# A change to a kernel

A Trainium2 kernel in raw Bass. Each change is traced through the code before it is run; then its result is given, and at the end why.

## The inputs

From the reference program:

~~~python
kernel_name = 'mk_gnn_ffn_d1_gnn_r8_7d8d88'
~~~

The reference program's inputs, by name, type and shape:

~~~text
x: float32 [1250, 512]
src: int32 [40000]
dst: int32 [40000]
L0_gnn_W1: float32 [512, 16]
L0_gnn_b1: float32 [16]
L0_gnn_W2: float32 [16, 512]
L0_gnn_b2: float32 [512]
L0_ffn_Wr: float32 [512, 8]
L0_ffn_br: float32 [8]
L0_ffn_W1: float32 [8, 512, 256]
L0_ffn_b1: float32 [8, 256]
L0_ffn_W2: float32 [8, 256, 512]
L0_ffn_b2: float32 [8, 512]
~~~

## The kernel

This version passes the check below. Parts that the changes do not touch are left out, as marked.

~~~python
import concourse.bass as bass
from concourse import mybir
from contextlib import ExitStack
F32 = mybir.dt.float32
BF16 = mybir.dt.bfloat16
I16 = mybir.dt.int16
I32 = mybir.dt.int32
ALU = mybir.AluOpType
ACT = mybir.ActivationFunctionType
X = mybir.AxisListType.X
N = 1250
D = 512
P = 128
NT = 10
TAIL = N - (NT - 1) * P
NB, EL, KE = 160, 250, 125
NC = 2 * NB
WD = 20
MC = NT * WD
GB, NG = 4, NB // 4
RING = 3
XB = 44
PR = 5
WS = 40
NWS, MS = NT * P // WS, NT * WS
NE, HID = 8, 256
SLOTS = (N - NE) // P + NE
ROW = D + 4
NOBODY = 1 << 20
EPS = 1e-5
GH = 16
G48 = 3 * GH
WC = GH + 8
def program(nc, x, edges, dst, gW1, gb1, gW2, gb2, Wr, br, fW1, fb1, fW2, fb2, out):
    ctx = ExitStack()
    with ctx:
        def sb(name, shape, dt):
            return ctx.enter_context(nc.sbuf_tensor(name, shape, dt))
        def sem(name):
            return ctx.enter_context(nc.semaphore(name))
        routed = nc.dram_tensor("routed", [SLOTS * P, ROW], F32, kind="Internal").ap()
        xt = sb("xt", [P, NT, ROW], F32)
        w1 = sb("w1", [P, NE, 4, HID], F32)
        w2 = sb("w2", [P, NE, 2, D], F32)
        b1t = sb("b1t", [P, 2, NE], F32)
        b2f = sb("b2f", [P, NE, D], F32)
        ct = [sb(f"ct{i}", [P, NT, NT * P], BF16) for i in range(2)]
        oh = sb("oh", [KE, RING, GB, P, 2], BF16)
        mvr = sb("mv", [P, RING * GB * MC * 2], BF16)
        mv = mvr[0:KE, :].rearrange("p (n g k c) -> p n g k c", n=RING, g=GB, k=MC)
        ir2 = sb("ir2", [KE, P, 2], I16)
        im2 = sb("im2", [KE, MC, 2], I16)
        R16 = sb("R16", [KE, NC], I16)
        Q16 = sb("Q16", [KE, NC], I16)
        G16 = sb("G16", [KE, NC], I16)
        D16 = sb("D16", [KE, NC], I16)
        row = sb("row", [1, 2, NB], F32)
        wl = sb("wl", [1, 8], F32)
        baseI = sb("baseI", [1, NB], I32)
        badI = sb("badI", [1, 2], I32)
        vio = sb("vio", [P, NT + 1], F32)
        onesf = sb("onesf", [P, P], F32)
        identf = sb("identf", [P, P], F32)
# ... lines 64 to 68 left out
        w0 = sb("w0", [P, 4, WC], F32)
        wc = sb("wc", [P, 4, WC], F32)
        w2t = sb("w2t", [P, 4, G48 + 1], F32)
# ... lines 72 to 80 left out
        st = sb("st", [P, NT, 6], F32)
        ag = sb("ag", [P, NT, 2], F32)
# ... lines 83 to 97 left out
        xnT = sb("xnT", [P, 2, D], F32)
        xs5 = sb("xs5", [P, SLOTS - 12, ROW], F32)
        def cut(region, n, cursor):
            a = region[:, cursor[0]:cursor[0] + n]
            cursor[0] += n
            return a
# ... lines 104 to 108 left out
        hq = xs5[0:KE, :, :].rearrange("p j c -> p (j c)")[:, 0:NT * NC // 2].bitcast(BF16).rearrange("p (q c) -> p q c", q=NT)
# ... lines 110 to 113 left out
        mm = cut(c1, 4, at)[0:NB // 2, :].rearrange("p (a h) -> p a h", a=2)
        dg = cut(c1, 2 * NB, at)[0:NB // 2, :].rearrange("p (a b h) -> p a b h", a=2, h=2)
# ... lines 116 to 121 left out
        yb = cut(c0, 4 * D, at).rearrange("p (a d) -> p a d", a=4)
        tw = xs5[0:KE, 0, 0:MS].bitcast(I16).rearrange("p (k two) -> p k two", two=2)
        K16 = xs5[0:KE, 1, 0:NC // 2].bitcast(I16)
        mvs = mvr[0:KE, :].rearrange("p (n a k c) -> p n a k c", n=RING, a=2, k=MS)
        def xs(j):
            return xs12[:, j, :] if j < 12 else xs5[:, j - 12, :]
        PS = [ctx.enter_context(nc.psum_tensor(f"ps{i}", [P, 512], F32)) for i in range(8)]
        pH = PS[6][:, 0:NT * WC].rearrange("p (q f) -> p q f", q=NT)
        pCs = PS[6][:, 0:WC]
        pWz = PS[6][0:G48, 0:NE]
        pBz = PS[6][:, NE:2 * NE]
        pX = [PS[0], PS[1], PS[3], PS[7]]
        pZ = PS[7][:, 0:NT * GH].rearrange("p (q f) -> p q f", q=NT)
        pBnd = PS[7][:, 0:2 * NB]
        pOut = PS[7][:, 0:NT]
        pBad = PS[5][0:1, 0:1]
        pDeg = PS[3][:, 0:NT]
        pA = [PS[4], PS[5], PS[2]]
        def window(b):
            return PS[b % PR][:, 0:MC]
        def columns(b):
            return window(b).rearrange("p (q i) -> p q i", q=NT)
        ABLK = [(0, 512), (512, 1024), (1024, 1280)]
        pLg = PS[6][:, 0:NT * NE].rearrange("p (q e) -> p q e", q=NT)
        pRk = PS[7][:, 0:NT * NE].rearrange("p (q e) -> p q e", q=NT)
        pCn = PS[3][:, 0:NE]
        s_edge = sem("s_edge")
        s_x = [sem(f"s_xl{i}") for i in range(4)]
        s_gw = sem("s_gw")
        s_w1 = sem("s_w1")
        s_w2 = sem("s_w2")
        s_it = sem("s_it")
        s_init = sem("s_init")
        s_pad = sem("s_pad")
        s_cst = sem("s_cst")
        s_s48 = sem("s_s48")
        s_pl = sem("s_pl")
        s_dv = sem("s_dv")
        s_dg = sem("s_dg")
        s_bnd = sem("s_bnd")
        s_zc = sem("s_zc")
        s_base = sem("s_base")
        s_hq = sem("s_hq")
        s_bn = sem("s_bn")
        s_ba = sem("s_ba")
        s_nw = sem("s_nw")
        s_cs = sem("s_cs")
        s_w2t = sem("s_w2t")
        s_wc = sem("s_wc")
        s_wz = sem("s_wz")
        s_xr = sem("s_xr")
        s_ve = sem("s_ve")
        s_sq = sem("s_sq")
        s_xp = sem("s_xp")
        s_xe = sem("s_xe")
        s_h = sem("s_h")
        s_xb = sem("s_xb")
# ... lines 179 to 220 left out
        def chain(eng, s):
            n = [0]
            def link(ins):
                n[0] += 1
                ins.then_inc(s, 1)
                eng.wait_ge(s, n[0])
            return link
        def bad(eng, name):
            r = eng.alloc_register(name)
            eng.wait_ge(s_flag, 1)
            eng.load([r], badI[0:1, 0:1])
            return r
        def places(eng, regs, b):
            eng.load(regs, baseI[0:1, b:b + len(regs)])
            return [eng.snap(r, min_val=0, max_val=N - 1) for r in regs]
        @block.sync
        def _(eng):
            eng.dma_start(eI.rearrange("p a c two -> p (a c two)").bitcast(I32), edges.rearrange("p a c -> p (a c)")).then_inc(s_edge, 16)
            eng.dma_start(dI, dst.rearrange("(b e) -> b e", b=NB // 2)).then_inc(s_edge, 16)
            eng.dma_start(w0[:, :, 0:GH], gW1.rearrange("(k p) f -> p k f", p=P)).then_inc(s_gw, 16)
            eng.dma_start(b2g[:, :], gb2.rearrange("(a d) -> a d", a=1).broadcast_to([P, D])).then_inc(s_gw, 16)
            eng.dma_start(b1g[:, :], gb1.rearrange("(a d) -> a d", a=1).broadcast_to([P, GH])).then_inc(s_gw, 16)
            for i in range(3):
                eng.dma_start(w2g[i * GH:(i + 1) * GH, :], gW2).then_inc(s_gw, 16)
            eng.dma_start(w0[:, :, GH:WC], Wr.rearrange("(k p) e -> p k e", p=P)).then_inc(s_gw, 16)
            eng.dma_start(w2g[G48:G48 + 1, :], gb2.rearrange("(a d) -> a d", a=1)).then_inc(s_gw, 16)
            eng.dma_start(brb[:, :], br.rearrange("(a e) -> a e", a=1).broadcast_to([P, NE])).then_inc(s_gw, 16)
            for e in range(NE):
                eng.dma_start(w1[:, e, :, :], fW1[e].rearrange("(k p) h -> p k h", p=P)).then_inc(s_w1, 16)
            for e in range(NE):
                eng.dma_start(w2[:, e, :, :], fW2[e].rearrange("(k p) o -> p k o", p=P)).then_inc(s_w2, 16)
            eng.dma_start(b1t[:, :, :], fb1).then_inc(s_w2, 16)
            eng.dma_start(b2f[:, :, :], fb2.rearrange("(a e) o -> a e o", a=1).broadcast_to([P, NE, D])).then_inc(s_w2, 16)
            eng.wait_ge(s_it, 1)
            for j in range(SLOTS):
                eng.dma_start(routed[j * P:(j + 1) * P, :], initr[:, :]).then_inc(s_init, 16)
            eng.wait_ge(s_scat, 16 * NT)
            for j in range(SLOTS):
                eng.dma_start(xs(j), routed[j * P:(j + 1) * P, :]).then_inc(s_xs[j], 16)
            for i in range(4):
                eng.wait_ge(s_out[i], 16 * len(range(i, SLOTS, 4)))
        @block.gpsimd
        def _(eng):
            eng.memset(identf[:, :], 0.0).then_inc(s_pl, 1)
            eng.memset(onesf[:, :], 1.0).then_inc(s_pl, 1)
            eng.iota(ir2[:, :, :], [[1, P], [0, 2]], base=0, channel_multiplier=0).then_inc(s_cst, 1)
            eng.iota(im2[:, :, :], [[1, MC], [0, 2]], base=0, channel_multiplier=0).then_inc(s_cst, 1)
            eng.wait_ge(s_pl, 2)
            eng.affine_select(out=identf[:, :], in_=identf[:, :], compare_op=ALU.not_equal, fill=1.0,
                              base=0, pattern=[[-1, P]], channel_multiplier=1).then_inc(s_cst, 1)
            eng.memset(ct[0][:, 5:NT, :].rearrange("p q d -> p (q d)").bitcast(F32), 0.0).then_inc(s_zc, 1)
            eng.memset(initr[:, 0:D + 2], 0.0).then_inc(s_pl, 1)
            eng.memset(initr[:, D + 2:ROW].bitcast(I32), NOBODY).then_inc(s_it, 1)
            eng.memset(xt[:, :, D + 3:ROW], 0.0).then_inc(s_pl, 1)
            eng.memset(identb[:, :], 0.0).then_inc(s_pl, 1)
            eng.memset(onesb[:, :], 1.0).then_inc(s_pl, 1)
            eng.memset(zerob[:, :], 0.0).then_inc(s_pl, 1)
            eng.memset(s48[:, :], 0.0).then_inc(s_pl, 1)
            eng.memset(upper[:, :], 1.0).then_inc(s_pl, 1)
            eng.memset(valid[:, :], 1.0).then_inc(s_pl, 1)
            eng.wait_ge(s_pl, 10)
            eng.affine_select(out=identb[:, :], in_=identb[:, :], compare_op=ALU.not_equal, fill=1.0,
                              base=0, pattern=[[-1, P]], channel_multiplier=1).then_inc(s_cst, 1)
            eng.affine_select(out=upper[:, :], in_=upper[:, :], compare_op=ALU.is_gt, fill=0.0,
                              base=0, pattern=[[1, P]], channel_multiplier=-1).then_inc(s_cst, 1)
            eng.iota(iotae[:, :, :], [[0, NT], [1, NE]], base=0, channel_multiplier=0,
                     allow_small_or_imprecise_dtypes=True).then_inc(s_cst, 1)
            eng.iota(k128[:, :, :], [[0, NE], [P, NT]], base=0, channel_multiplier=0,
                     allow_small_or_imprecise_dtypes=True).then_inc(s_cst, 1)
            eng.iota(iotaj[:, :, :], [[1, SLOTS], [0, NE]], base=0, channel_multiplier=0,
                     allow_small_or_imprecise_dtypes=True).then_inc(s_cst, 1)
            eng.iota(xt[:, :, D + 2].bitcast(I32), [[P, NT]], base=0, channel_multiplier=1).then_inc(s_cst, 1)
            for i in range(3):
                eng.affine_select(out=s48[:, :], in_=s48[:, :], compare_op=ALU.not_equal, fill=1.0,
                                  base=-GH * i, pattern=[[-1, GH]], channel_multiplier=1).then_inc(s_s48, 1)
                eng.wait_ge(s_s48, i + 1)
            eng.affine_select(out=valid[:, :], in_=valid[:, :], compare_op=ALU.is_gt, fill=0.0,
                              base=N, pattern=[[-P, NT]], channel_multiplier=-1).then_inc(s_cst, 1)
            eng.wait_ge(s_gw, 16 * 9)
            for q in range(NT):
                eng.wait_ge(s_bn, q + 1)
                eng.wait_ge(s_xp, q + 1)
                eng.tensor_tensor(xt[:, q, 0:D], xt[:, q, 0:D], b2g[:, :], ALU.add).then_inc(s_xb, 1)
            eng.wait_ge(s_init, 16 * SLOTS)
            eng.wait_ge(s_st, 1)
            eng.wait_ge(s_pos, 1)
            for q in range(NT):
                r = N - q * P if q == NT - 1 else P
                eng.indirect_dma_start(
                    out=routed, out_offset=bass.IndirectOffsetOnAxis(ap=posi[0:r, q:q + 1], axis=0),
                    in_=xt[0:r, q, :], in_offset=None).then_inc(s_scat, 16)
            for j in range(SLOTS):
                eng.wait_ge(s_f2, j + 1)
                eng.indirect_dma_start(
                    out=out, out_offset=bass.IndirectOffsetOnAxis(ap=xs(j)[:, D + 2:D + 3].bitcast(I32), axis=0),
                    in_=yb[:, j % 4, :], in_offset=None, bounds_check=N - 1, oob_is_err=False).then_inc(s_out[j % 4], 16)
        @block.scalar
        def _(eng):
            eng.wait_ge(s_pad, 1)
            for i in range(3):
                eng.dma_start(xt[:, 3 * i:3 * i + 3, 0:D],
                              x[3 * i * P:(3 * i + 3) * P, :].rearrange("(q p) d -> p q d", p=P)).then_inc(s_x[i], 16)
            eng.dma_start(xt[0:N - 9 * P, 9, 0:D], x[9 * P:N, :]).then_inc(s_x[3], 16)
            def transposed(n):
                eng.wait_ge(s_xp, n + 1)
                if n >= 2:
                    eng.wait_ge(s_h, n - 1)
                eng.activation(xnT[:, n % 2, :], PS[5][:, :], ACT.Copy).then_inc(s_xe, 1)
            regs = [eng.alloc_register(f"act_b{i}") for i in range(8)]
            eng.wait_ge(s_zc, 2)
            eng.wait_ge(s_base, 1)
            for b in range(NB):
                if b % 8 == 0:
                    base = places(eng, regs, b)
                if b == GB * 5 + 1:
                    eng.wait_ge(s_cs, 2)
                    eng.activation(w2t[:, :, :], PS[5][:, 0:4 * (G48 + 1)].rearrange("p (k f) -> p k f", k=4), ACT.Copy).then_inc(s_w2t, 1)
                if b == GB * 16:
                    eng.wait_ge(s_ve, 1)
                    eng.activation(sm[:, 1, :], sm[:, 0, :], ACT.Sqrt).then_inc(s_sq, 1)
                if (b - XB) % 8 == 5 and 0 <= (b - XB) // 8 < NT:
                    transposed((b - XB) // 8)
                eng.wait_ge(s_blk, b + 1)
                eng.wait_ge(s_ev, b)
                eng.activation(ct[0][:, :, bass.ds(base[b % 8] + 1, WD - 1)], columns(b)[:, :, 1:WD], ACT.Copy).then_inc(s_ev, 1)
            eng.wait_ge(s_ve, 2)
            eng.activation(sm[:, 1, :], sm[:, 0, :], ACT.Sqrt).then_inc(s_sq, 1)
            with eng.If_ne(bad(eng, "act_bad"), 0):
                eng.wait_ge(s_sve, 1)
                eng.activation(sm[:, 1, :], sm[:, 0, :], ACT.Sqrt).then_inc(s_ssq, 1)
            for layer in range(2):
                for i, (a, b) in enumerate(ABLK):
                    eng.wait_ge(s_ag, 3 * layer + i + 1)
                    eng.activation(aggT[0:G48, a:b], pA[i][0:G48, 0:b - a], ACT.Copy).then_inc(s_age, 1)
            eng.wait_ge(s_ve, 3)
            eng.activation(sm[:, 1, :], sm[:, 0, :], ACT.Sqrt).then_inc(s_sq, 1)
            def routed_t(j):
                eng.wait_ge(s_ft, j + 1)
                if j >= 2:
                    eng.wait_ge(s_fh, j - 1)
                eng.activation(xnT[:, j % 2, :], PS[j % 2][:, :], ACT.Copy).then_inc(s_fx, 1)
            def relu(j):
                eng.wait_ge(s_fp, j + 1)
                if j >= 2:
                    eng.wait_ge(s_fy, j - 1)
                for m in range(2):
                    last = eng.activation(hT[:, j % 2, m * P:(m + 1) * P], PS[4 + j % 2][:, m * P:(m + 1) * P],
                                          ACT.Relu, bias=b1t[:, m, ex[j]])
                last.then_inc(s_fr, 1)
# ... lines 370 to 373 left out
            ex = [bass.ds(eng.snap(r, min_val=0, max_val=NE - 1), 1) for r in ereg]
            routed_t(0)
            for j in range(SLOTS + 1):
                if j >= 1:
                    relu(j - 1)
                if j + 1 < SLOTS:
                    routed_t(j + 1)
        @block.tensor
        def _(eng):
            eng.wait_ge(s_cst, 3)
            eng.wait_ge(s_dg, 1)
            eng.matmul(pBnd, onesf[0:NB // 2, :], dg.rearrange("p a b h -> p (a b h)"), start=True, stop=True).then_inc(s_bnd, 1)
            between = {}
            def weights(k):
                if k == 0:
                    eng.wait_ge(s_gw, 16 * 9)
                last = eng.matmul(pCs, onesf[:, :], w0[:, k, :], start=k == 0, stop=k == 3)
                if k == 3:
                    last.then_inc(s_cs, 1)
            def across(k):
                n = G48 + 1
                last = eng.transpose(PS[5][:, k * n:(k + 1) * n], w2g[:, k * P:(k + 1) * P], identf[0:n, 0:n])
                if k == 3:
                    last.then_inc(s_cs, 1)
            def shares(k):
                if k == 0:
                    eng.wait_ge(s_wc, 2)
                if k < 4:
                    eng.matmul(pWz, w2t[:, k, 0:G48], wc[:, k, GH:WC], start=k == 0, stop=k == 3)
                else:
                    last = eng.matmul(pBz, onesf[:, :], wb[:, k - 4, :], start=k == 4, stop=k == 7)
                    if k == 7:
                        last.then_inc(s_wz, 1)
            def turned(n, k):
                if k == 0:
                    if n % 3 == 0:
                        eng.wait_ge(s_x[n // 3], 16)
                    if n == 0:
                        eng.wait_ge(s_w2t, 1)
                        eng.wait_ge(s_pad, 1)
                    eng.wait_ge(s_xe, n)
                last = eng.transpose(PS[5][:, k * P:(k + 1) * P], xt[:, n, k * P:(k + 1) * P], identf[:, :])
                if k == 3:
                    last.then_inc(s_xp, 1)
            def times(n, k):
                if k == 0:
                    if n == 0:
                        eng.wait_ge(s_wc, 4)
                    eng.wait_ge(s_xe, n + 1)
                last = eng.matmul(pH[:, n, :], xnT[:, n % 2, k * P:(k + 1) * P], wc[:, k, :], start=k == 0, stop=k == 3)
                if k == 3:
                    last.then_inc(s_h, 1)
            for k in range(4):
                between[12 + k] = (weights, k)
                between[16 + k] = (across, k)
                for n in range(NT):
                    between[XB + 8 * n + k] = (turned, n, k)
                    between[XB + 8 * (n + 1) + 4 + k] = (times, n, k)
            for k in range(8):
                between[XB - 8 + k] = (shares, k)
            for g in range(NG):
                eng.wait_ge(s_gen, g + 1)
                if g == 0:
                    eng.wait_ge(s_hq, 1)
                for i in range(GB):
                    b = GB * g + i
                    if b >= PR:
                        eng.wait_ge(s_car, b - PR + 1)
                    for c in range(2):
                        last = eng.matmul(window(b), oh[:, g % RING, i, :, c], mv[:, g % RING, i, :, c],
                                          start=c == 0, stop=c == 1)
                    last.then_inc(s_blk, 1)
                    for c in range(2):
                        last = eng.matmul(pOut, oh[:, g % RING, i, :, c], hq[:, :, 2 * b + c],
                                          start=b == 0 and c == 0, stop=b == NB - 1 and c == 1)
                    if i == GB - 1:
                        last.then_inc(s_free, 1)
                    if b in between:
                        between[b][0](*between[b][1:])
            def degrees(cs):
                for k in range(NT):
                    for q in range(NT):
                        for c in cs:
                            last = eng.matmul(pDeg[:, k:k + 1], c[:, q, k * P:(k + 1) * P], onesb[:, 0:1],
                                              start=q == 0 and c is cs[0], stop=q == NT - 1 and c is cs[-1])
                return last
            eng.wait_ge(s_cst, 10)
            eng.wait_ge(s_ev, NB)
            eng.wait_ge(s_car, NB)
            degrees(ct[0:1]).then_inc(s_deg, 1)
            eng.wait_ge(s_vio, 1)
            eng.matmul(pBad, vio[:, NT:NT + 1], onesf[:, 0:1], start=True, stop=True).then_inc(s_bad, 1)
            flag = bad(eng, "pe_bad")
            with eng.If_ne(flag, 0):
                ps = PS[0]
                with eng.Fori(0, NWS) as t:
# ... lines 470 to 478 left out
                    eng.matmul(ps[:, 0:2], zerob[:, :], onesb[:, 0:2], start=False, stop=True,
                               skip_group_check=True).then_inc(s_swin, 1)
                eng.wait_ge(s_sc, 3 * NWS + 1)
                degrees(ct).then_inc(s_sdeg, 1)
            def aggregate(cs):
                for i, (a, b) in enumerate(ABLK):
                    o = pA[i][0:G48, 0:b - a]
                    for q in range(NT):
                        for c in cs:
                            eng.matmul(o, h3[:, q, :], c[:, q, a:b], start=q == 0 and c is cs[0], stop=False)
                    for k in range(a // P, b // P):
                        last = eng.matmul(pA[i][0:G48, k * P - a:(k + 1) * P - a], h3[:, k, :], identb[:, :],
                                          start=False, stop=k == b // P - 1)
                    last.then_inc(s_ag, 1)
# ... lines 493 to 516 left out
            eng.matmul(PS[7][:, 0:NT * NE], onesb[:, :], pre[:, 0, 7:17, :], start=False, stop=True)
            eng.matmul(pCn, onesb[:, :], pre[:, 0, 17, :], start=True, stop=True).then_inc(s_rk, 1)
            def feed(j):
                eng.wait_ge(s_f0, j + 1)
                if j >= 2:
                    eng.wait_ge(s_fx, j - 1)
                for k in range(4):
                    last = eng.transpose(PS[j % 2][:, k * P:(k + 1) * P], xn[:, j % 2, k * P:(k + 1) * P], identf[:, :])
                last.then_inc(s_ft, 1)
            def up(j):
                eng.wait_ge(s_fx, j + 1)
                if j >= 2:
                    eng.wait_ge(s_f1, j - 1)
                for k in range(4):
                    last = eng.matmul(PS[2 + j % 2][:, 0:HID], xnT[:, j % 2, k * P:(k + 1) * P], w1[:, ex[j], k, :],
                                      start=k == 0, stop=k == 3)
                last.then_inc(s_fh, 1)
            def turn(j):
                eng.wait_ge(s_f1, j + 1)
                if j >= 2:
                    eng.wait_ge(s_fr, j - 1)
                for k in range(2):
                    last = eng.transpose(PS[4 + j % 2][:, k * P:(k + 1) * P], hp[:, j % 2, k * P:(k + 1) * P], identf[:, :])
                last.then_inc(s_fp, 1)
            def down(j):
                eng.wait_ge(s_fr, j + 1)
                if j >= 2:
                    eng.wait_ge(s_f2, j - 1)
                for k in range(2):
                    last = eng.matmul(PS[6 + j % 2][:, :], hT[:, j % 2, k * P:(k + 1) * P], w2[:, ex[j], k, :],
                                      start=k == 0, stop=k == 1)
                last.then_inc(s_fy, 1)
# ... lines 549 to 563 left out
                    down(j - 1)
        @block.vector
        def _(eng):
            link = chain(eng, s_dv)
            eng.memset(xt[96:P, NT - 1, 0:D], 0.0).then_inc(s_pad, 1)
            eng.memset(ct[0][:, 0:5, :].rearrange("p q d -> p (q d)").bitcast(F32), 0.0).then_inc(s_zc, 1)
            eng.wait_ge(s_edge, 32)
            sI, tI = eI[:, 0, :, 0], eI[:, 1, :, 0]
            dv = dI.rearrange("p (h e) -> p h e", h=2)
            link(eng.tensor_reduce(mm[:, 0, :], dv, X, ALU.min))
            link(eng.tensor_reduce(mm[:, 1, :], dv, X, ALU.max))
            eng.wait_ge(s_cst, 3)
            shape = [NB // 2, NB // 2, 2]
            for a in range(2):
                ins = eng.tensor_tensor(dg[:, a, :, :], identf[0:NB // 2, 0:NB // 2].unsqueeze(2).to_broadcast(shape),
                                        mm[:, a, :].unsqueeze(1).to_broadcast(shape), ALU.mult)
                if a == 0:
                    link(ins)
                else:
                    ins.then_inc(s_dg, 1)
            link(eng.tensor_scalar(R16[:, :], sI, P - 1, None, ALU.bitwise_and))
            link(eng.tensor_scalar(Q16[:, :], sI, 7, None, ALU.logical_shift_right))
            link(eng.tensor_copy(D16[:, :], tI))
            link(eng.scalar_tensor_tensor(out=G16[:, :], in0=Q16[:, :], scalar=float(WD), in1=D16[:, :],
                                          op0=ALU.mult, op1=ALU.add))
            for q in range(NT):
                last = eng.tensor_scalar(hq[:, q, :], Q16[:, :], q, None, ALU.is_equal)
            last.then_inc(s_hq, 1)
            eng.wait_ge(s_bnd, 1)
            gv = G16[:, :].rearrange("p (b c) -> p b c", c=2)
            link(eng.tensor_tensor(gv, gv, pBnd[0:KE, 0:NB].unsqueeze(2).to_broadcast([KE, NB, 2]), ALU.subtract))
            link(eng.tensor_copy(row[:, :, :], pBnd[0:1, :].rearrange("p (a b) -> p a b", a=2)))
            gap = rt[0:1, :, :, :].rearrange("p a q e -> p (a q e)")
            link(eng.tensor_tensor(gap[:, 0:NB - 1], row[:, 1, 0:NB - 1], row[:, 0, 1:NB], ALU.subtract))
            link(eng.tensor_reduce(wl[:, 0:1], gap[:, 0:NB - 1], X, ALU.max))
            link(eng.tensor_scalar(wl[:, 1:2], wl[:, 0:1], 0.0, None, ALU.is_le))
            eng.tensor_scalar(baseI[:, :], row[:, 0, :], wl[:, 1:2], None, ALU.mult).then_inc(s_base, 1)
            def stats(q):
                link(eng.bn_stats(st[:, q, :], xt[:, q, 0:D]))
                link(eng.bn_aggr(ag[:, q, :], st[:, q, :]))
            def newton(r, n, link):
                v, s, a = sm[:, 0, 0:n], sm[:, 1, 0:n], sm[:, 2, 0:n]
                y = sm[:, 3, 0:n]
                link(eng.reciprocal(y, s))
                link(eng.tensor_tensor(a, y, y, ALU.mult))
                link(eng.tensor_tensor(a, a, v, ALU.mult))
                link(eng.tensor_scalar(a, a, -0.5, 1.5, ALU.mult, ALU.add))
                link(eng.tensor_tensor(r, y, a, ALU.mult))
            v, s, a, y, r = (sm[:, i, :] for i in (0, 1, 2, 3, 4))
            first = [lambda: eng.reciprocal(y, s),
                     lambda: eng.tensor_tensor(a, y, y, ALU.mult),
                     lambda: eng.tensor_tensor(a, a, v, ALU.mult),
                     lambda: eng.tensor_scalar(a, a, -0.5, 1.5, ALU.mult, ALU.add),
                     lambda: eng.tensor_tensor(r, y, a, ALU.mult)]
            regs = [eng.alloc_register(f"dve_b{i}") for i in range(8)]
            base = [None]
            def carry(b):
                if b % 8 == 0:
                    base[0] = places(eng, regs, b)
                eng.wait_ge(s_ev, b + 1)
                eng.wait_ge(s_car, b)
                col = ct[0][:, :, bass.ds(base[0][b % 8], 1)]
                eng.tensor_tensor(col, col, columns(b)[:, :, 0:1], ALU.add).then_inc(s_car, 1)
            def onehot(g, o, w, i2, k, at, n):
                b = GB * g + at
                return eng.tensor_tensor(
                    o[:, g % RING, at:at + n], i2[:, :, :].unsqueeze(1).to_broadcast([KE, n, w, 2]),
                    k[:, 2 * b:2 * (b + n)].rearrange("p (b c) -> p b c", c=2).unsqueeze(2).to_broadcast([KE, n, w, 2]),
                    ALU.is_equal)
            eng.wait_ge(s_pad, 1)
            eng.wait_ge(s_zc, 2)
            eng.wait_ge(s_base, 1)
            for g in range(NG + 2):
                if RING <= g < NG:
                    eng.wait_ge(s_free, g - RING + 1)
                for i, half in enumerate(((oh, P, ir2, R16, 0, 2), (oh, P, ir2, R16, 2, 2),
                                          (mv, MC, im2, G16, 0, 2), (mv, MC, im2, G16, 2, 2))):
                    if g < NG:
                        last = onehot(g, *half)
                        if i == 3:
                            last.then_inc(s_gen, 1)
                    if g >= 2:
                        carry(GB * (g - 2) + i)
                q = g - 3
                if 0 <= q < NT:
                    if q % 3 == 0:
                        eng.wait_ge(s_x[q // 3], 16)
                    eng.bn_stats(st[:, q, :], xt[:, q, 0:D]).then_inc(s_bn, 1)
                if 1 <= q <= NT:
                    eng.wait_ge(s_bn, q)
                    eng.bn_aggr(ag[:, q - 1, :], st[:, q - 1, :]).then_inc(s_ba, 1)
                if q == NT + 1:
                    eng.wait_ge(s_ba, NT)
                    eng.tensor_scalar(sm[:, 0, :], ag[:, :, 1], EPS, None, ALU.add).then_inc(s_ve, 1)
                k = g - 18
                if 0 <= k < len(first):
                    eng.wait_ge(s_sq, 1)
                    eng.wait_ge(s_nw, k)
                    first[k]().then_inc(s_nw, 1)
                if g == 6:
                    eng.wait_ge(s_cs, 1)
                    eng.scalar_tensor_tensor(out=wc[:, :, :], in0=pCs.unsqueeze(1).to_broadcast([P, 4, WC]), scalar=-1.0 / D,
                                             in1=w0[:, :, :], op0=ALU.mult, op1=ALU.add).then_inc(s_wc, 1)
                if g == 7:
                    eng.wait_ge(s_wc, 1)
                    eng.wait_ge(s_w2t, 1)
                    eng.tensor_tensor(wb[:, :, :], wc[:, :, GH:WC], w2t[:, :, G48:G48 + 1].to_broadcast([P, 4, NE]), ALU.mult).then_inc(s_wc, 1)
                if g == 12:
                    eng.wait_ge(s_wz, 1)
                    eng.tensor_copy(wz[:, :], pWz).then_inc(s_wc, 1)
                    eng.tensor_copy(bz[:, :], pBz).then_inc(s_wc, 1)
                if g == 35:
                    eng.wait_ge(s_h, NT)
                    eng.wait_ge(s_wc, 4)
                    eng.tensor_tensor(xr[:, :, :], pH[:, :, GH:WC], bz[:, :].unsqueeze(1).to_broadcast([P, NT, NE]), ALU.add).then_inc(s_xr, 1)
            eng.wait_ge(s_cst, 10)
            eng.wait_ge(s_free, NG)
            link(eng.tensor_scalar(vio[:, 0:NT], pOut, 256.0, None, ALU.is_gt))
            eng.tensor_reduce(vio[:, NT:NT + 1], vio[:, 0:NT], X, ALU.max).then_inc(s_vio, 1)
            link(eng.tensor_tensor(gap[:, 0:NB], row[:, 1, :], row[:, 0, :], ALU.subtract))
            link(eng.tensor_reduce(wl[:, 2:3], gap[:, 0:NB], X, ALU.max))
            link(eng.tensor_scalar(wl[:, 3:4], wl[:, 2:3], float(WD), None, ALU.is_ge))
            link(eng.tensor_tensor(wl[:, 4:5], wl[:, 3:4], wl[:, 1:2], ALU.subtract))
            eng.wait_ge(s_deg, 1)
            eng.tensor_scalar(sm[:, 0, :], pDeg, 1.0, None, ALU.add).then_inc(s_ve, 1)
            eng.wait_ge(s_bad, 1)
            eng.tensor_scalar(badI[:, 0:1], pBad, wl[:, 4:5], 1.0, ALU.add, ALU.add).then_inc(s_flag, 1)
            flag = bad(eng, "dve_bad")
            eng.wait_ge(s_sq, 2)
            dinv = sm[:, 5, :]
            newton(dinv, NT, link)
            with eng.If_ne(flag, 0):
                slink = chain(eng, s_sk)
                slink(eng.scalar_tensor_tensor(out=K16, in0=D16[:, :], scalar=float(NT), in1=Q16[:, :],
                                               op0=ALU.mult, op1=ALU.add))
                slink(eng.tensor_copy(tw[:, 0:MC, :], im2[:, :, :]))
# ... lines 700 to 702 left out
                with eng.Fori(0, NWS) as t:
# ... lines 704 to 712 left out
                    eng.wait_ge(s_sgen, eng.snap(t * (NC // 4) + NC // 4))
                    eng.tensor_scalar(tw[:, :, :], tw[:, :, :], float(MS), None, ALU.add).then_inc(s_sc, 1)
                    eng.wait_ge(s_swin, t + 1)
                    p = PS[0][:, 0:MS].rearrange("p (i q) -> p q i", q=NT)
                    to = bass.ds(t * WS, WS)
                    eng.tensor_copy(ct[0][:, :, to], p).then_inc(s_sc, 1)
                    eng.wait_ge(s_sc, eng.snap(t * 3 + 3))
                    eng.tensor_tensor(ct[1][:, :, to], p, ct[0][:, :, to], ALU.subtract).then_inc(s_sc, 1)
                eng.wait_ge(s_sdeg, 1)
                eng.tensor_scalar(sm[:, 0, :], pDeg, 1.0, None, ALU.add).then_inc(s_sve, 1)
                eng.wait_ge(s_ssq, 1)
                newton(dinv, NT, slink)
            db = dinv.unsqueeze(2).to_broadcast([P, NT, GH])
            def split(a):
                link(eng.tensor_copy(h3[:, :, 0:GH], a))
                link(eng.tensor_tensor(gsm[:, 1], a, h3[:, :, 0:GH], ALU.subtract))
                link(eng.tensor_copy(h3[:, :, GH:2 * GH], gsm[:, 1]))
                eng.tensor_tensor(h3[:, :, 2 * GH:G48], gsm[:, 1], h3[:, :, GH:2 * GH], ALU.subtract).then_inc(s_h3, 1)
            link(eng.tensor_tensor(sm[:, 3, :], dinv, sm[:, 4, :], ALU.mult))
            link(eng.tensor_tensor(gsm[:, 0], pH[:, :, 0:GH], sm[:, 3, :].unsqueeze(2).to_broadcast([P, NT, GH]), ALU.mult))
# ... lines 733 to 739 left out
            for q in range(NT + 2):
                if q < NT:
                    eng.wait_ge(s_o, q + 1)
                    eng.scalar_tensor_tensor(out=xt[:, q, 0:D], in0=pX[q % 4][:, :], scalar=dinv[:, q:q + 1],
                                             in1=xt[:, q, 0:D], op0=ALU.mult, op1=ALU.add).then_inc(s_x1, 1)
                if 1 <= q <= NT:
                    eng.wait_ge(s_x1, q)
                    eng.bn_stats(st[:, q - 1, :], xt[:, q - 1, 0:D]).then_inc(s_bn, 1)
                if q >= 2:
                    eng.wait_ge(s_bn, NT + q - 1)
                    eng.bn_aggr(ag[:, q - 2, :], st[:, q - 2, :]).then_inc(s_ba, 1)
            eng.wait_ge(s_ba, 2 * NT)
            eng.tensor_scalar(sm[:, 0, :], ag[:, :, 1], EPS, None, ALU.add).then_inc(s_ve, 1)
            eng.wait_ge(s_lg, 1)
            eng.wait_ge(s_xr, 1)
# ... lines 755 to 762 left out
            eng.scalar_tensor_tensor(out=xt[:, :, D + 1], in0=ag[:, :, 0], scalar=-1.0, in1=rstd,
                                     op0=ALU.mult, op1=ALU.mult).then_inc(s_st, 1)
            link(eng.tensor_tensor(rt[:, 4], rt[:, 5], rstd.unsqueeze(2).to_broadcast([P, NT, NE]), ALU.mult))
            link(eng.tensor_tensor(rt[:, 0], rt[:, 4], brb[:, :].unsqueeze(1).to_broadcast([P, NT, NE]), ALU.add))
# ... lines 767 to 775 left out
            for i, s in enumerate((1, 2, 4, 8)):
# ... lines 777 to 779 left out
                else:
                    ins.then_inc(s_oho, 1)
            eng.wait_ge(s_rk, 1)
            link(eng.tensor_tensor(cmp_, pCn.unsqueeze(2).to_broadcast([P, NE, NT]), k128[:, :, :], ALU.is_gt))
# ... lines 784 to 800 left out
            def ready(j):
                eng.wait_ge(s_xs[j], 16)
                if j >= 2:
                    eng.wait_ge(s_ft, j - 1)
                eng.tensor_scalar(xn[:, j % 2, :], xs(j)[:, 0:D], xs(j)[:, D:D + 1], xs(j)[:, D + 1:D + 2],
                                  ALU.mult, ALU.add).then_inc(s_f0, 1)
            def hidden(j):
                eng.wait_ge(s_fh, j + 1)
                if j >= 2:
                    eng.wait_ge(s_fp, j - 1)
                eng.tensor_copy(hp[:, j % 2, :], PS[2 + j % 2][:, 0:HID]).then_inc(s_f1, 1)
            def final(j):
                eng.wait_ge(s_fy, j + 1)
                if j >= 4:
                    eng.wait_ge(s_out[j % 4], 16 * (j // 4))
                y = yb[:, j % 4, :]
                link(eng.tensor_tensor(y, PS[6 + j % 2][:, :], b2f[:, ex[j], :], ALU.add))
                eng.tensor_tensor(y, y, xs(j)[:, 0:D], ALU.add).then_inc(s_f2, 1)
            eng.wait_ge(s_w2, 16 * (NE + 2))
            ready(0)
# ... lines 821 to 828 left out
_INS = ["x", "src", "dst", "L0_gnn_W1", "L0_gnn_b1", "L0_gnn_W2", "L0_gnn_b2", "L0_ffn_Wr", "L0_ffn_br",
        "L0_ffn_W1", "L0_ffn_b1", "L0_ffn_W2", "L0_ffn_b2"]
def kernel(**inputs):
# ... lines 832 to 837 left out
    for name in _INS:
# ... lines 839 to 845 left out
        args.append(nc.dram_tensor(f"in_{name}", a.shape, _mybir.dt.from_np(a.dtype), kind="ExternalInput").ap())
    args.append(nc.dram_tensor("out_0", (N, D), F32, kind="ExternalOutput").ap())
# ... lines 848 to 851 left out
~~~

## The check

Each version is built for the chip and then run in the instruction-level simulator with its race detector on. The run must end, and the outputs must be finite and agree with the reference within bounds. A version can fail by a data race, a semaphore race, a deadlock, NaN or inf, wrong values, a read of memory that it has not written, or a refusal by the build. The simulator fills memory that was never written with NaN and refuses most reads of bytes that still belong to an earlier tile.

## Change 1, to the kernel above

~~~diff
--- before.py
+++ after.py
@@ -19,7 +19,9 @@
 MC = NT * WD
 GB, NG = 4, NB // 4
 RING = 3
-XB = 44
+XE = 2
+XB = 16
+LAG = 6
 PR = 5
 WS = 40
 NWS, MS = NT * P // WS, NT * WS
@@ -139,6 +141,8 @@
         pA = [PS[4], PS[5], PS[2]]
         def window(b):
             return PS[b % PR][:, 0:MC]
+        def turning(n):
+            return PS[3 + n] if n < XE else PS[5]
         def columns(b):
             return window(b).rearrange("p (q i) -> p q i", q=NT)
         ABLK = [(0, 512), (512, 1024), (1024, 1280)]
@@ -157,6 +161,8 @@
         s_s48 = sem("s_s48")
         s_pl = sem("s_pl")
         s_dv = sem("s_dv")
+        s_key = sem("s_key")
+        s_pl2 = sem("s_pl2")
         s_dg = sem("s_dg")
         s_bnd = sem("s_bnd")
         s_zc = sem("s_zc")
@@ -245,6 +251,8 @@
             eng.dma_start(w0[:, :, GH:WC], Wr.rearrange("(k p) e -> p k e", p=P)).then_inc(s_gw, 16)
             eng.dma_start(w2g[G48:G48 + 1, :], gb2.rearrange("(a d) -> a d", a=1)).then_inc(s_gw, 16)
             eng.dma_start(brb[:, :], br.rearrange("(a e) -> a e", a=1).broadcast_to([P, NE])).then_inc(s_gw, 16)
+            for i in range(4):
+                eng.wait_ge(s_x[i], 16)
             for e in range(NE):
                 eng.dma_start(w1[:, e, :, :], fW1[e].rearrange("(k p) h -> p k h", p=P)).then_inc(s_w1, 16)
             for e in range(NE):
@@ -316,30 +324,31 @@
                     in_=yb[:, j % 4, :], in_offset=None, bounds_check=N - 1, oob_is_err=False).then_inc(s_out[j % 4], 16)
         @block.scalar
         def _(eng):
-            eng.wait_ge(s_pad, 1)
             for i in range(3):
                 eng.dma_start(xt[:, 3 * i:3 * i + 3, 0:D],
                               x[3 * i * P:(3 * i + 3) * P, :].rearrange("(q p) d -> p q d", p=P)).then_inc(s_x[i], 16)
+            eng.wait_ge(s_pad, 1)
             eng.dma_start(xt[0:N - 9 * P, 9, 0:D], x[9 * P:N, :]).then_inc(s_x[3], 16)
             def transposed(n):
                 eng.wait_ge(s_xp, n + 1)
                 if n >= 2:
                     eng.wait_ge(s_h, n - 1)
-                eng.activation(xnT[:, n % 2, :], PS[5][:, :], ACT.Copy).then_inc(s_xe, 1)
+                eng.activation(xnT[:, n % 2, :], turning(n)[:, :], ACT.Copy).then_inc(s_xe, 1)
+            eng.wait_ge(s_cs, 2)
+            eng.activation(w2t[:, :, :], PS[5][:, 0:4 * (G48 + 1)].rearrange("p (k f) -> p k f", k=4), ACT.Copy).then_inc(s_w2t, 1)
+            for n in range(XE):
+                transposed(n)
             regs = [eng.alloc_register(f"act_b{i}") for i in range(8)]
             eng.wait_ge(s_zc, 2)
             eng.wait_ge(s_base, 1)
             for b in range(NB):
                 if b % 8 == 0:
                     base = places(eng, regs, b)
-                if b == GB * 5 + 1:
-                    eng.wait_ge(s_cs, 2)
-                    eng.activation(w2t[:, :, :], PS[5][:, 0:4 * (G48 + 1)].rearrange("p (k f) -> p k f", k=4), ACT.Copy).then_inc(s_w2t, 1)
                 if b == GB * 16:
                     eng.wait_ge(s_ve, 1)
                     eng.activation(sm[:, 1, :], sm[:, 0, :], ACT.Sqrt).then_inc(s_sq, 1)
-                if (b - XB) % 8 == 5 and 0 <= (b - XB) // 8 < NT:
-                    transposed((b - XB) // 8)
+                if (b - XB) % 8 == 5 and XE <= (b - XB) // 8 + XE < NT:
+                    transposed((b - XB) // 8 + XE)
                 eng.wait_ge(s_blk, b + 1)
                 eng.wait_ge(s_ev, b)
                 eng.activation(ct[0][:, :, bass.ds(base[b % 8] + 1, WD - 1)], columns(b)[:, :, 1:WD], ACT.Copy).then_inc(s_ev, 1)
@@ -380,9 +389,6 @@
                     routed_t(j + 1)
         @block.tensor
         def _(eng):
-            eng.wait_ge(s_cst, 3)
-            eng.wait_ge(s_dg, 1)
-            eng.matmul(pBnd, onesf[0:NB // 2, :], dg.rearrange("p a b h -> p (a b h)"), start=True, stop=True).then_inc(s_bnd, 1)
             between = {}
             def weights(k):
                 if k == 0:
@@ -408,11 +414,13 @@
                 if k == 0:
                     if n % 3 == 0:
                         eng.wait_ge(s_x[n // 3], 16)
-                    if n == 0:
+                    if n == NT - 1:
+                        eng.wait_ge(s_pad, 1)
+                    if n == XE:
                         eng.wait_ge(s_w2t, 1)
-                        eng.wait_ge(s_pad, 1)
-                    eng.wait_ge(s_xe, n)
-                last = eng.transpose(PS[5][:, k * P:(k + 1) * P], xt[:, n, k * P:(k + 1) * P], identf[:, :])
+                    if n >= XE:
+                        eng.wait_ge(s_xe, n)
+                last = eng.transpose(turning(n)[:, k * P:(k + 1) * P], xt[:, n, k * P:(k + 1) * P], identf[:, :])
                 if k == 3:
                     last.then_inc(s_xp, 1)
             def times(n, k):
@@ -423,14 +431,23 @@
                 last = eng.matmul(pH[:, n, :], xnT[:, n % 2, k * P:(k + 1) * P], wc[:, k, :], start=k == 0, stop=k == 3)
                 if k == 3:
                     last.then_inc(s_h, 1)
+            eng.wait_ge(s_cst, 3)
             for k in range(4):
-                between[12 + k] = (weights, k)
-                between[16 + k] = (across, k)
+                weights(k)
+            for k in range(4):
+                across(k)
+            eng.wait_ge(s_dg, 1)
+            eng.matmul(pBnd, onesf[0:NB // 2, :], dg.rearrange("p a b h -> p (a b h)"), start=True, stop=True).then_inc(s_bnd, 1)
+            for n in range(XE):
+                for k in range(4):
+                    turned(n, k)
+            for k in range(8):
+                between[4 + k] = (shares, k)
+            for k in range(4):
                 for n in range(NT):
-                    between[XB + 8 * n + k] = (turned, n, k)
-                    between[XB + 8 * (n + 1) + 4 + k] = (times, n, k)
-            for k in range(8):
-                between[XB - 8 + k] = (shares, k)
+                    if n >= XE:
+                        between[XB + 8 * (n - XE) + k] = (turned, n, k)
+                    between[XB + 8 * (n + 1 - XE) + 4 + k] = (times, n, k)
             for g in range(NG):
                 eng.wait_ge(s_gen, g + 1)
                 if g == 0:
@@ -439,6 +456,8 @@
                     b = GB * g + i
                     if b >= PR:
                         eng.wait_ge(s_car, b - PR + 1)
+                    elif b >= 3:
+                        eng.wait_ge(s_xe, b - 2)
                     for c in range(2):
                         last = eng.matmul(window(b), oh[:, g % RING, i, :, c], mv[:, g % RING, i, :, c],
                                           start=c == 0, stop=c == 1)
@@ -570,37 +589,37 @@
             eng.wait_ge(s_edge, 32)
             sI, tI = eI[:, 0, :, 0], eI[:, 1, :, 0]
             dv = dI.rearrange("p (h e) -> p h e", h=2)
-            link(eng.tensor_reduce(mm[:, 0, :], dv, X, ALU.min))
-            link(eng.tensor_reduce(mm[:, 1, :], dv, X, ALU.max))
+            eng.tensor_reduce(mm[:, 0, :], dv, X, ALU.min).then_inc(s_key, 1)
+            eng.tensor_reduce(mm[:, 1, :], dv, X, ALU.max).then_inc(s_key, 1)
+            eng.tensor_scalar(Q16[:, :], sI, 7, None, ALU.logical_shift_right).then_inc(s_key, 1)
+            eng.tensor_copy(D16[:, :], tI).then_inc(s_key, 1)
+            eng.wait_ge(s_key, 2)
             eng.wait_ge(s_cst, 3)
             shape = [NB // 2, NB // 2, 2]
             for a in range(2):
-                ins = eng.tensor_tensor(dg[:, a, :, :], identf[0:NB // 2, 0:NB // 2].unsqueeze(2).to_broadcast(shape),
-                                        mm[:, a, :].unsqueeze(1).to_broadcast(shape), ALU.mult)
-                if a == 0:
-                    link(ins)
-                else:
-                    ins.then_inc(s_dg, 1)
-            link(eng.tensor_scalar(R16[:, :], sI, P - 1, None, ALU.bitwise_and))
-            link(eng.tensor_scalar(Q16[:, :], sI, 7, None, ALU.logical_shift_right))
-            link(eng.tensor_copy(D16[:, :], tI))
-            link(eng.scalar_tensor_tensor(out=G16[:, :], in0=Q16[:, :], scalar=float(WD), in1=D16[:, :],
-                                          op0=ALU.mult, op1=ALU.add))
-            for q in range(NT):
-                last = eng.tensor_scalar(hq[:, q, :], Q16[:, :], q, None, ALU.is_equal)
-            last.then_inc(s_hq, 1)
+                last = eng.tensor_tensor(dg[:, a, :, :], identf[0:NB // 2, 0:NB // 2].unsqueeze(2).to_broadcast(shape),
+                                         mm[:, a, :].unsqueeze(1).to_broadcast(shape), ALU.mult)
+            last.then_inc(s_dg, 1)
+            eng.wait_ge(s_key, 4)
+            eng.scalar_tensor_tensor(out=G16[:, :], in0=Q16[:, :], scalar=float(WD), in1=D16[:, :],
+                                     op0=ALU.mult, op1=ALU.add).then_inc(s_key, 1)
+            eng.tensor_scalar(R16[:, :], sI, P - 1, None, ALU.bitwise_and).then_inc(s_key, 1)
+            eng.wait_ge(s_cs, 1)
+            eng.scalar_tensor_tensor(out=wc[:, :, :], in0=pCs.unsqueeze(1).to_broadcast([P, 4, WC]), scalar=-1.0 / D,
+                                     in1=w0[:, :, :], op0=ALU.mult, op1=ALU.add).then_inc(s_wc, 1)
+            eng.wait_ge(s_key, 6)
             eng.wait_ge(s_bnd, 1)
             gv = G16[:, :].rearrange("p (b c) -> p b c", c=2)
-            link(eng.tensor_tensor(gv, gv, pBnd[0:KE, 0:NB].unsqueeze(2).to_broadcast([KE, NB, 2]), ALU.subtract))
-            link(eng.tensor_copy(row[:, :, :], pBnd[0:1, :].rearrange("p (a b) -> p a b", a=2)))
+            eng.tensor_tensor(gv, gv, pBnd[0:KE, 0:NB].unsqueeze(2).to_broadcast([KE, NB, 2]), ALU.subtract).then_inc(s_key, 1)
+            eng.tensor_copy(row[:, :, :], pBnd[0:1, :].rearrange("p (a b) -> p a b", a=2)).then_inc(s_key, 1)
+            eng.wait_ge(s_key, 8)
             gap = rt[0:1, :, :, :].rearrange("p a q e -> p (a q e)")
-            link(eng.tensor_tensor(gap[:, 0:NB - 1], row[:, 1, 0:NB - 1], row[:, 0, 1:NB], ALU.subtract))
-            link(eng.tensor_reduce(wl[:, 0:1], gap[:, 0:NB - 1], X, ALU.max))
-            link(eng.tensor_scalar(wl[:, 1:2], wl[:, 0:1], 0.0, None, ALU.is_le))
-            eng.tensor_scalar(baseI[:, :], row[:, 0, :], wl[:, 1:2], None, ALU.mult).then_inc(s_base, 1)
-            def stats(q):
-                link(eng.bn_stats(st[:, q, :], xt[:, q, 0:D]))
-                link(eng.bn_aggr(ag[:, q, :], st[:, q, :]))
+            def where(k):
+                eng.wait_ge(s_pl2, k)
+                (lambda: eng.tensor_tensor(gap[:, 0:NB - 1], row[:, 1, 0:NB - 1], row[:, 0, 1:NB], ALU.subtract).then_inc(s_pl2, 1),
+                 lambda: eng.tensor_reduce(wl[:, 0:1], gap[:, 0:NB - 1], X, ALU.max).then_inc(s_pl2, 1),
+                 lambda: eng.tensor_scalar(wl[:, 1:2], wl[:, 0:1], 0.0, None, ALU.is_le).then_inc(s_pl2, 1),
+                 lambda: eng.tensor_scalar(baseI[:, :], row[:, 0, :], wl[:, 1:2], None, ALU.mult).then_inc(s_base, 1))[k]()
             def newton(r, n, link):
                 v, s, a = sm[:, 0, 0:n], sm[:, 1, 0:n], sm[:, 2, 0:n]
                 y = sm[:, 3, 0:n]
@@ -618,6 +637,8 @@
             regs = [eng.alloc_register(f"dve_b{i}") for i in range(8)]
             base = [None]
             def carry(b):
+                if b == 0:
+                    eng.wait_ge(s_base, 1)
                 if b % 8 == 0:
                     base[0] = places(eng, regs, b)
                 eng.wait_ge(s_ev, b + 1)
@@ -632,7 +653,6 @@
                     ALU.is_equal)
             eng.wait_ge(s_pad, 1)
             eng.wait_ge(s_zc, 2)
-            eng.wait_ge(s_base, 1)
             for g in range(NG + 2):
                 if RING <= g < NG:
                     eng.wait_ge(s_free, g - RING + 1)
@@ -642,8 +662,14 @@
                         last = onehot(g, *half)
                         if i == 3:
                             last.then_inc(s_gen, 1)
-                    if g >= 2:
-                        carry(GB * (g - 2) + i)
+                    if g == 0:
+                        where(i)
+                    if 0 <= GB * g + i - LAG < NB:
+                        carry(GB * g + i - LAG)
+                if g == 0:
+                    for q in range(NT):
+                        last = eng.tensor_scalar(hq[:, q, :], Q16[:, :], q, None, ALU.is_equal)
+                    last.then_inc(s_hq, 1)
                 q = g - 3
                 if 0 <= q < NT:
                     if q % 3 == 0:
@@ -660,15 +686,11 @@
                     eng.wait_ge(s_sq, 1)
                     eng.wait_ge(s_nw, k)
                     first[k]().then_inc(s_nw, 1)
-                if g == 6:
-                    eng.wait_ge(s_cs, 1)
-                    eng.scalar_tensor_tensor(out=wc[:, :, :], in0=pCs.unsqueeze(1).to_broadcast([P, 4, WC]), scalar=-1.0 / D,
-                                             in1=w0[:, :, :], op0=ALU.mult, op1=ALU.add).then_inc(s_wc, 1)
-                if g == 7:
+                if g == 1:
                     eng.wait_ge(s_wc, 1)
                     eng.wait_ge(s_w2t, 1)
                     eng.tensor_tensor(wb[:, :, :], wc[:, :, GH:WC], w2t[:, :, G48:G48 + 1].to_broadcast([P, 4, NE]), ALU.mult).then_inc(s_wc, 1)
-                if g == 12:
+                if g == 3:
                     eng.wait_ge(s_wz, 1)
                     eng.tensor_copy(wz[:, :], pWz).then_inc(s_wc, 1)
                     eng.tensor_copy(bz[:, :], pBz).then_inc(s_wc, 1)
~~~

### Trace

1. Hunks in order.
- Constants: `XE = 2`, `XB = 16`, `LAG = 6`.
- `turning(n)`: PS[3] for n=0, PS[4] for n=1, PS[5] otherwise.
- New semaphores `s_key`, `s_pl2`.
- Sync waits on `s_x[0..3]` before the `w1` loads.
- ACT: the `s_pad` wait moves below three x loads. The `w2t` copy and `transposed(0..1)` move before the b loop. The in-loop index is shifted by XE.
- PE: `weights`, `across`, the `pBnd` matmul and `turned(0..1)` run before the loop. New `between` keys. New `s_xe` wait for b=3,4.
- DVE: prologue links become `s_key` counts. `wc` moves to the prologue. The base chain becomes `where(k)` at g=0, `hq` moves to the end of g=0, `stats` is removed.
- DVE loop: the `s_base` wait moves into `carry(0)`, carry lags by 6, `wb` is at g=1, `wz`/`bz` at g=3.

2. Do the early x loads meet the pad memset? The memset writes `xt[96:P, NT - 1, 0:D]`. The three loads write q=0..8. Only the fourth (rows 0..97 of q=9) overlaps it, and it follows `wait_ge(s_pad, 1)`. `turned(9)` waits `s_x[3]` and `s_pad`. Pool's early writes touch columns D+2 and up. Sync's new waits depend only on these loads, and `s_pad` comes from DVE's first instruction, so no cycle forms.

3. Prologue progress and first reads.
- PE waits `s_cst` 3: two iotas and the `identf` select, which itself follows `s_pl` 2, so `onesf` is covered.
- `weights(0)` waits `s_gw` 144 = 9 DMAs, covering `w0` and `w2g`. `s_cs` reaches 1, then 2.
- DVE raises `s_dg` needing only `s_edge` and `s_cst`, then waits `s_cs` 1 and `s_bnd` 1. PE supplies both without further DVE work.
- `wc` reads `w0`, ordered through `s_cs` 1 behind PE's `s_gw` wait.
- `turned(0)` waits `s_x[0]`, which covers q=0..2.
- ACT waits `s_cs` 2, then `s_xp` 1 and 2; all arrive before PE's loop.

4. `s_key` counts, all from DVE, whose queue the Trainium skill (PSUM — Partial Sum Buffer) gives as strict FIFO: mm 1,2; Q16 3; D16 4; G16 5; R16 6; gv 7; row 8.
- `dg` reads `mm` after wait 2.
- G16 reads Q16 and D16 after wait 4.
- The in-place `gv` follows wait 6.
- `onehot`, `where` and `hq` follow wait 8.
The Trainium skill (VectorE: DVE Perf Modes) warns that same-engine read-after-write needs a semaphore; each pair above has one.

5. `where(k)` at g=0, i=0..3 waits `s_pl2` 0,1,2,3: gap, then `wl[0]`, then `wl[1]`, then `baseI`. Each reader follows its writer's increment. `carry(0)` waits `s_base` before `places` loads `baseI`, and ACT keeps its own wait. The later rewrite of `gap` comes after the `s_pl2` 2 wait, which covers the reduce that read it. No printed line calls `stats`; both statistics loops are inline.

6. PS[3] and PS[4] now hold transposes and are also `window(3)` and `window(4)`. Can PE overwrite them while ACT reads? The `elif b >= 3` branch covers exactly b=3,4: b=3 waits `s_xe` 1 (PS[3] copied), b=4 waits `s_xe` 2 (PS[4] copied). From b=5 the `s_car` wait takes over, for example b=8 on PS[3] waits `s_car` 4. Both window matmuls begin with `start=c == 0`, so stale bits do not matter.

7. PS[5]. `across` writes columns 0:196, and ACT copies them after `s_cs` 2. The next write is `turned(2)` at b=16, behind `s_w2t` 1 (`n == XE`). Later `turned(n)` waits `s_xe` n, the copy of n-1.

8. PS[6].
- DVE reads `pCs` (`s_wc` 1), then writes `wb` at g=1 (`s_wc` 2, after `s_w2t`).
- `shares(0)` at b=4 writes `pWz` only after `s_wc` 2.
- DVE copies `pWz` and `pBz` after `s_wz` (b=11), raising `s_wc` to 4.
- `times(0)` at b=12 waits `s_wc` 4 before writing `pH`.
The groups are sequential in the bank, so no `start` clears an open group.

9. PS[7]. `pBnd` is read by `gv` and `row` (keys 7, 8). PE's first `pOut` write at b=0 follows `s_gen` 1 and `s_hq` 1, both issued after the wait on key 8. `hq` is complete before that first read through the same `s_hq` wait.

10. `between` keys. shares 4..11. turned(n) at 8n..8n+3 for n=2..9 (16..75). times(n) at 8n+12..8n+15 (12..87). Residues mod 8 are 0..3 and 4..7, and times starts at 12, so no key is overwritten.
ACT's `transposed(n)` sits at b=8n+5. b=13 gives index 1 and is rejected, b=21 gives 2, b=77 gives 9.
- n=2 waits `s_xp` 3 (PE b=19) and `s_h` 1 (PE b=15, the reader of `xnT[:, 0]`).
- `turned(3)` at b=24 and `times(2)` at b=28 wait `s_xe` 3, made at ACT b=21, which needs only blocks up to 20.
- Last: `times(9)` at b=84 waits `s_xe` 10 from b=77. `s_h` reaches 10 well before g=35.

11. Does LAG=6 deadlock? DVE at (g,i) carries 4g+i-6.
- `s_gen` g+1 needs carries up to 4g-4, a block of group g-1.
- PE block 4g+3 needs `s_car` 4g-1, i.e. carry 4g-2, made at DVE (g+1, 0). That point waits `s_free` g-1 and, in `carry`, `s_ev` 4g-1 and `s_car` 4g-2.
- g=1: carries 0 and 1 need blocks 0 and 1; `wb` follows, and PE first needs it after block 4.
- g=3: carries 6..9 need blocks up to 9. `s_wz` needs block 11, which needs `s_car` 7 (carry 6, at i=0) and `s_gen` 3. Block 12 needs `s_gen` 4 and `s_car` 8, both issued before DVE's `s_wz` wait.
- ACT b=64 waits `s_ve` 1 from g=14, whose carries stop at 53. DVE g=18 waits `s_sq` 1, needing block 63, `s_car` 59, made at g=16.
- End: g=41 gives 158 and 159, so `s_car` reaches 160.

12. `ct[0]` columns. `carry(b)` still waits `s_ev` b+1 and `s_car` b. It writes column base[b], while later ACT copies start at base[b']+1. With non-decreasing bases these lie above it, independent of the lag.

13. Operands. New PSUM readers are ACT and DVE only, each with one PSUM tensor input. The `turned` transposes are fp32 into 128-column slices of one bank. No SBUF is added. The placement of `eI`, `wb`, `wz`, `bz` and the semaphores in lines 179 to 220 are left out.

14. Weighing. No unordered access, miscount or cycle appeared in the printed lines. The riskiest new access is the reuse of PS[3] and PS[4] by `window(3)` and `window(4)`, closed by `eng.wait_ge(s_xe, b - 2)`. Next comes `times(0)` into PS[6], closed by `eng.wait_ge(s_wc, 4)`. The forecast is a pass.

Verdict before the run: it passes the check (chance of passing: 85 in 100).

### Result

The version passed the check.

## Why change 1 passed

A near version failed with a data race:

~~~text
RaceCondition: Single-core race (core 0)
WRITE(xt) without proper synchronization with prior op WRITE(xt) which is DVE instruction #1, but this WRITE is only synchronized with DVE instructions through #0. The current op is SDMA packets on HWDGE queue of Activation (qActDynamicHW) engines 0,1,2,3,4,5,6,7,8,9,10,11,12,13 (#3 on engine 0).
Prior Instruction I-4963 : DVE Memset out=[dt.float32@xt_set+500004:[[5160, 32], [1, 512]]] mode=Const constant=0  update:S[s_pad]++1
[cut]
~~~

From that version to this one:

~~~diff
--- before.py
+++ after.py
@@ -328,4 +328,5 @@
                 eng.dma_start(xt[:, 3 * i:3 * i + 3, 0:D],
                               x[3 * i * P:(3 * i + 3) * P, :].rearrange("(q p) d -> p q d", p=P)).then_inc(s_x[i], 16)
+            eng.wait_ge(s_pad, 1)
             eng.dma_start(xt[0:N - 9 * P, 9, 0:D], x[9 * P:N, :]).then_inc(s_x[3], 16)
             def transposed(n):
@@ -442,5 +443,5 @@
                     turned(n, k)
             for k in range(8):
-                between[5 + k] = (shares, k)
+                between[4 + k] = (shares, k)
             for k in range(4):
                 for n in range(NT):
@@ -637,4 +638,6 @@
             base = [None]
             def carry(b):
+                if b == 0:
+                    eng.wait_ge(s_base, 1)
                 if b % 8 == 0:
                     base[0] = places(eng, regs, b)
@@ -688,5 +691,5 @@
                     eng.wait_ge(s_w2t, 1)
                     eng.tensor_tensor(wb[:, :, :], wc[:, :, GH:WC], w2t[:, :, G48:G48 + 1].to_broadcast([P, 4, NE]), ALU.mult).then_inc(s_wc, 1)
-                if g == 4:
+                if g == 3:
                     eng.wait_ge(s_wz, 1)
                     eng.tensor_copy(wz[:, :], pWz).then_inc(s_wc, 1)
~~~

The place most easily broken was the tail load of x. The change moves ACT's `eng.wait_ge(s_pad, 1)` from the top of the block to below the three large loads. Those write `xt` slices q=0..8 and never meet DVE's `memset(xt[96:P, NT - 1, 0:D], 0.0)`. The fourth, `dma_start(xt[0:N - 9 * P, 9, 0:D], ...)`, writes partitions 0..97 of q=9, since 1250 - 1152 = 98, so partitions 96 and 97 are written by both. The wait now stands directly before that load and closes the pair.

The near version lacked that wait. Its message names a write to `xt` from the Activation queue against DVE instruction #1, a memset of 32 partitions by 512 elements that raises `s_pad`. Fourteen engines (0..13) fit a 98-partition transfer: the Trainium skill (DMA: Bandwidth & Descriptors) gives k as the largest value up to 16 dividing the slowest dimension, and 98 = 14 × 7.

The rule comes from the message and from the Trainium skill (Trainium Architecture — The Big Picture): engines synchronize only through semaphores, so two writers of the same bytes issued by different engines need one. On a chip a late memset would zero rows 1248 and 1249 of x (not run). The original kernel was protected by the same wait at the top of the block.

The trace in hindsight. Step 2 decided it: it found that only the fourth load overlaps the pad memset and quoted the `s_pad` wait before it, the line the near version lacked.

Step 12 holds, but it assumed non-decreasing bases without showing them. Where the ordering test passes, each block's minimum is at most its maximum, which is at most the next block's minimum, so the bases do not decrease. The ordering test `gap = row[:, 1, b] - row[:, 0, b+1] <= 0` can fail, and then `baseI = row[:, 0, :] * wl[:, 1:2]` sets every base to 0; carries then touch column 0 and ACT copies columns 1..19, which is what keeps them apart there.

Step 13 rested on left-out placements of `eI`, `wb`, `wz`, `bz`; the pass settles them for the simulator only.

To carry over. When a wait at the head of a block is moved down to let DMAs start early, compute the partition and column range of each DMA above and below it against the write that the semaphore signals. A tail tile whose row count passes the start of a padding memset still needs the wait.
